# A change to a kernel

A Trainium2 kernel in raw Bass. Each change is traced through the code before it is run; then its result is given, and at the end why.

## The inputs

The reference program's inputs, by name, type and shape:

~~~text
L0_attn_x: float32 [16, 256, 128]
L0_attn_W_qkv: float32 [128, 384]
L0_attn_ln_gamma: float32 [8]
L0_attn_ln_beta: float32 [8]
L0_attn_W_proj: float32 [128, 128]
L0_attn_b_proj: float32 [128]
L0_ffn_Win: float32 [128, 64]
L0_ffn_bin_: float32 [64]
L0_ffn_W1: float32 [64, 16]
L0_ffn_b1: float32 [64, 16]
L0_ffn_W2: float32 [64, 16]
L0_ffn_b2: float32 [64]
L0_ffn_Wout: float32 [64, 128]
L0_ffn_bout: float32 [128]
L1_attn_Wq: float32 [128, 128]
L1_attn_bq: float32 [128]
L1_attn_Wk: float32 [128, 128]
L1_attn_bk: float32 [128]
L1_attn_Wv: float32 [128, 128]
L1_attn_bv: float32 [128]
L1_attn_Wo: float32 [128, 128]
L1_attn_bo: float32 [128]
L1_ffn_gamma: float32 [128]
L1_ffn_beta: float32 [128]
L1_ffn_w_q: float32 [2048, 128]
L1_ffn_keys: float32 [8, 32, 2, 128]
L1_ffn_key_in: float32 [1024, 128]
L1_ffn_key_out: float32 [1024, 128]
~~~

## The kernel

This version passes the check below. Parts that the changes do not touch are left out, as marked.

~~~python
import concourse.bass as bass
from concourse import mybir
from contextlib import ExitStack
import numpy as np
P = 128
D = 128
BATCH, SEQ = 16, 256
T = BATCH * SEQ
NT = T // P
HEADS, HD = 16, 8
WIN = 64
GT = 4
# ... lines 13 to 18 left out
PH, NK, KD, TOPK = 8, 32, 128, 8
# ... lines 20 to 26 left out
def build(nc, A, out):
# ... lines 28 to 32 left out
    with ctx:
# ... lines 34 to 37 left out
        def sems(stage, names):
            return {n: sem(f"{stage}_{n}") for n in names.split()}
# ... lines 40 to 86 left out
        weff = sb("weff", [P, 2 * PH * NK])
        kinT = sb("kinT", [P, NCH, 4, NK])
# ... lines 89 to 93 left out
        def cut(at, *shape):
            n = int(np.prod(shape))
            v = work[:, at:at + n]
            if len(shape) == 2:
                v = v.rearrange("p (a b) -> p a b", b=shape[1])
            if len(shape) == 3:
                v = v.rearrange("p (a b c) -> p a b c", b=shape[1], c=shape[2])
            if len(shape) == 4:
                v = v.rearrange("p (a b c d) -> p a b c d", b=shape[1], c=shape[2], d=shape[3])
            return v, at + n
        bank = [ctx.enter_context(nc.psum_tensor(f"bank{i}", [P, 512], fp32)) for i in range(8)]
        s_x = sem("s_x")
        s_id = sem("s_id")
        s_wf = sem("s_wf")
        s_w = sem("s_w")
        s_out = sem("s_out")
        s_go = sem("s_go")
        s_set = sem("s_set")
        s_setp = sem("s_setp")
        s_ps = sem("s_ps")
        pr = sems("pr", "stat aggr nm ve sd rstd xn tr ev sq")
        ff = sems("ff", "s h hs o cb x")
        L0 = sems("l0", "hm wc xq xv kM qk v sq rsum ln y0 nt rs qn qt qT kT st mx sub ex pt pe pv vb rec on ot oe y cb x")
# ... lines 117 to 123 stand in the diff
        last_x[2] = (L0["x"], NP_)
        last_x[3] = (ff["x"], 2 + 2 * NG)
        last_x[4] = (pk["x"], 1 + NT)
        last_x[5] = (L1["x"], 1 + NP_)
        last_x[6] = (pk["x"], 1 + 2 * NT)
        h_ff, o = cut(0, 2, NJ, GW)
        hsum, _ = cut(o, 2, GW)
        xq0, o = cut(0, 2, 2 * P)
        xv0, o = cut(o, 2, 2 * P)
# ... lines 133 to 153 left out
        m8, o = cut(o, 2, 8)
# ... lines 155 to 157 left out
        ones, o = cut(o, P)
# ... lines 159 to 174 left out
        NPAIR = NT // 2
# ... lines 176 to 185 left out
        top8, o = cut(o, 2, 2 * PH, 8)
        cand, o = cut(o, PH, 20)
        topP = bank[7][:, 0:128].rearrange("p (c r) -> p c r", r=8)
        c8 = bank[7][:, 128:192].rearrange("p (h r) -> p h r", r=8)
        eq1 = bank[7][:, 192:208]
        xrest = bank[7][:, 256:512].rearrange("p (k h) -> p k h", h=PH)
        cz, o = cut(o, 2, PH, 8)
        guard, o = cut(o, PH)
        negT, o = cut(o, 2, PH)
        zsum, o = cut(o, PH)
# ... lines 196 to 202 stand in the diff
        csb, o = cut(o, 2, NE)
        assert o <= 20000, o
        FAR = 1e15
# ... lines 206 to 211 stand in the diff
            return top8[:, par, q * PH:(q + 1) * PH, 0:2].unsqueeze(1).to_broadcast([P, NK, PH, 2])
        def rowblock(par, b):
            return rows5[:, par, b, :].rearrange("p (k h r) -> p k h r", h=PH, r=2)
        keysn, o = cut(20000, 4, P)
        keysT, o = cut(o, 512)
        wqn, o = cut(o, 16, P)
        kinn, o = cut(o, NCH, P)
        block = ctx.enter_context(nc.Block())
        NWF, NW = 14, 28
# ... lines 221 to 226 left out
        def _(sp):
# ... lines 228 to 244 left out
            load_ffn(bout_bc[:, :], A["L0_ffn_bout"].rearrange("(o d) -> o d", o=1).to_broadcast([P, D]))
# ... lines 246 to 269 left out
            for n in range(2 * NT):
                sp.wait_ge(pk["T"], 2 * n + 1)
# ... lines 272 to 280 left out
        def _(pool):
            def add_row(row, done):
                with pool.Fori(0, NG) as g:
                    xg = x_sb[:, bass.ds(g * GT, GT), :]
                    nc.gpsimd.tensor_tensor(xg, xg, row[:, :].unsqueeze(1).to_broadcast([P, GT, D]),
                                            ALU.add).then_inc(done, 1)
            def head_keys_0(s):
                def inside(u):
                    return not isinstance(u, int) or 0 <= u < NP_
                def masked(u, par):
# ... lines 291 to 293 left out
                    pool.sem_inc(s_go, 1)
# ... lines 295 to 310 left out
                def sequence(u, par):
                    masked(u + 2, par)
                    for_qk(u + 4, par)
                    for_v(u + 2, par)
# ... lines 315 to 318 left out
                with pool.Fori(0, NP_ // 2 - 3) as i:
# ... lines 320 to 323 left out
            def values(s):
                nc.gpsimd.tensor_copy(xs1, xT[:, 0:SEQ]).then_inc(s["xs"], 1)
                with pool.Fori(1, NP_) as b:
                    pool.wait_ge(s["qv"], b)
                    nc.gpsimd.tensor_copy(xs1, xT[:, bass.ds(b * SEQ, SEQ)]).then_inc(s["xs"], 1)
            def product_keys(s, f):
                pool.wait_ge(s["bsc"], 2 * f + 2)
                def normed(n, par):
                    base = f * NT
                    if not (f == 0 and isinstance(n, int) and n < 2):
                        pool.wait_ge(s["sim"], base + n - 1)
                    if not (f == 0 and isinstance(n, int) and n < 1):
                        pool.wait_ge(s["zt"], base + n)
                    nc.gpsimd.tensor_copy(xs5, xT[:, bass.ds(n * P, P)]).then_inc(s["xs"], 1)
                    pool.wait_ge(s["xs"], base + n + 1)
                    pool.sem_inc(s_go, 1)
                    nc.gpsimd.tensor_scalar(zT[:, par, :].rearrange("p (c t) -> p t c", c=4),
                                            xs5.rearrange("p (t c) -> p t c", c=4), bna[:, 0:1], bnb[:, 0:1],
                                            ALU.mult, ALU.add).then_inc(s["zt"], 1)
                def combine(m, par, gpar):
                    base = f * NT
                    pool.wait_ge(s["g"], 4 * NPAIR * f + 2 * (m - par) + 4)
                    pool.wait_ge(s["ce"], 2 * (base + m) + 2)
                    if not (f == 0 and isinstance(m, int) and m < 2):
                        pool.wait_ge(s["y"], base + m - 1)
                    pool.sem_inc(s_go, 1)
                    for half in range(2):
                        last = nc.gpsimd.tensor_tensor(
                            cg[:, par, :].rearrange("p (j t) -> p j t", j=NCH)[:, :, half * 64:half * 64 + 64],
# ... lines 353 to 376 stand in the diff
                    for c in range(4):
                        tile(4 * q + c, c % 2, 1 - c // 2)
                for n in range(NT - 4, NT):
                    tile(n, n % 2, 1 - n // 2 % 2, ahead=False)
                combine(NT - 2, 0, 1)
                combine(NT - 1, 1, 1)
            nc.gpsimd.memset(rowsD[:, :, :, :], 0.0).then_inc(pk["dz"], 1)
            pool.sem_inc(pk["cg"], 2)
            for k in range(STAGES):
# ... lines 386 to 399 left out
                if k == 3 or k == 5:
                    pool.wait_ge(pr["ev"], 2 + (k + 1) * NG)
                    product_keys(pk, (k - 3) // 2)
        @block.vector
        def _(dve):
            dve.sem_inc(pk["x"], 1)
            dve.sem_inc(ff["x"], 2)
            dve.sem_inc(L0["sub"], 4)
            dve.sem_inc(L1["x"], 1)
            def setup_ffn():
                dve.wait_ge(s_wf, 16 * NWF)
                nc.vector.tensor_scalar(b1e[:, :], w1c[:, :], bin2[:, 0:1], None, ALU.mult).then_inc(s_set, 1)
                dve.wait_ge(s_set, 1)
                nc.vector.tensor_tensor(b1e[:, :], b1e[:, :], b1c[:, :], ALU.add).then_inc(s_set, 1)
                nc.vector.tensor_copy(b2r[:, :], b2c[:, 0:1].to_broadcast([M_FF, P])).then_inc(s_set, 1)
                for j in range(JPE):
                    nc.vector.tensor_scalar(w2o[:, j, :], wout2[:, :], w2c[:, j:j + 1], None,
                                            ALU.mult).then_inc(s_set, 1)
                dve.wait_ge(s_ps, 1)
                nc.vector.tensor_tensor(ffn_add[:, :], bank[0][:, 0:D], bout_bc[:, :], ALU.add).then_inc(s_set, 1)
                dve.wait_ge(s_set, SET_FFN - 1)
                nc.vector.tensor_scalar(ffn_add[:, :], ffn_add[:, :], 0.5, None, ALU.mult).then_inc(s_set, 1)
            def setup_rest():
                dve.wait_ge(s_w, 16 * NW)
                nc.vector.tensor_reduce(hm8[:, :], hmask[:, :].rearrange("p (g j) -> p j g", j=8), X,
                                        ALU.add).then_inc(L0["hm"], 1)
                nc.vector.tensor_reduce(hm4[:, :], hmask[:, :].rearrange("p (g j) -> p j g", j=4), X,
                                        ALU.add).then_inc(L1["hm"], 1)
                dve.wait_ge(L0["hm"], 1)
                w = wqkv[:, 0:2 * D].rearrange("p (h d) -> p h d", d=HD)
                nc.vector.tensor_reduce(wmean[:, :], w, X, ALU.add).then_inc(L0["wc"], 1)
                nc.vector.memset(epsc[:, :], LN_EPS).then_inc(L0["hm"], 1)
                nc.vector.tensor_scalar(ghalf[:, :], gcol[:, :], -0.5, None, ALU.mult).then_inc(L0["hm"], 1)
                dve.wait_ge(L0["wc"], 1)
                nc.vector.scalar_tensor_tensor(wqk[:, :].rearrange("p (h d) -> p h d", d=HD),
                                               wmean[:, :].unsqueeze(2).to_broadcast([P, 2 * HEADS, HD]), -1.0 / HD, w,
                                               ALU.mult, ALU.add).then_inc(L0["wc"], 1)
                dve.wait_ge(L0["hm"], 3)
                nc.vector.tensor_scalar(gk[:, :], hm8[:, :], ghalf[:, 0:1], None, ALU.mult).then_inc(s_set, 1)
                nc.vector.tensor_scalar(bk[:, :], hm8[:, :], bcol[:, 0:1], None, ALU.mult).then_inc(s_set, 1)
# ... lines 440 to 448 left out
            def statistics(first, count, s, updated):
                dve.wait_ge(s["x"], updated)
                dve.sem_inc(s_go, 1)
# ... lines 452 to 454 left out
            def prep(k):
# ... lines 456 to 460 left out
                dve.wait_ge(s["stat"], (k + 1) * NT)
                even, odd = stats[:, :, 1], stats[:, :, 4]
                nc.vector.tensor_tensor(negmean[:, :], even, odd, ALU.add).then_inc(s["aggr"], 1)
                nc.vector.tensor_tensor(mdiff[:, :], even, odd, ALU.subtract).then_inc(s["aggr"], 1)
                nc.vector.tensor_tensor(vareps[:, :], stats[:, :, 2], stats[:, :, 5], ALU.add).then_inc(s["aggr"], 1)
                dve.wait_ge(s["aggr"], 3 * (k + 1))
                nc.vector.tensor_scalar(negmean[:, :], negmean[:, :], -0.5, None, ALU.mult).then_inc(s["nm"], 1)
                nc.vector.scalar_tensor_tensor(mdiff[:, :], mdiff[:, :], 0.25, mdiff[:, :], ALU.mult,
                                               ALU.mult).then_inc(s["sq"], 1)
                nc.vector.tensor_scalar(vareps[:, :], vareps[:, :], 1.0 / D, LN_EPS, ALU.mult,
                                        ALU.add).then_inc(s["sq"], 1)
                dve.wait_ge(s["sq"], 2 * (k + 1))
                nc.vector.tensor_tensor(vareps[:, :], vareps[:, :], mdiff[:, :], ALU.add).then_inc(s["ve"], 1)
# ... lines 474 to 477 left out
                def feature_statistics(n):
                    dve.wait_ge(s["ev"], 2 + base + n + 1)
                    last = nc.vector.bn_stats(bnst[:, n, :], xT[:, n * GW:(n + 1) * GW])
                    if n == NG - 1:
                        last.then_inc(pk["bst"], 1)
# ... lines 483 to 495 left out
            def ffn(s, f):
                base = f * NG
                def sums(g, par):
                    if not (isinstance(g, int) and g < 2 and f == 0):
                        dve.wait_ge(s["o"], base + g + 1)
                    for i in range(NJ - JPE):
                        j = JPE + i
                        dve.wait_ge(s["h"], NJ * (base + g) + i + 1)
                        if i == 0:
                            nc.vector.tensor_scalar(hsum[:, par, :], h_ff[:, par, j, :], w2c[:, j:j + 1], None,
                                                    ALU.mult).then_inc(s["hs"], 1)
                        else:
                            dve.wait_ge(s["hs"], (NJ - JPE) * (base + g) + i)
                            nc.vector.scalar_tensor_tensor(hsum[:, par, :], h_ff[:, par, j, :], w2c[:, j:j + 1],
                                                           hsum[:, par, :], ALU.mult, ALU.add).then_inc(s["hs"], 1)
# ... lines 511 to 526 left out
            def l0(s):
# ... lines 528 to 535 left out
                def scale(u):
                    if not inside(u):
                        return
                    dve.wait_ge(s["y0"], u + 1)
                    nc.vector.tensor_tensor(step0, root0, root0, ALU.mult).then_inc(s["nt"], 1)
                    dve.wait_ge(s["nt"], 2 * u + 1)
                    nc.vector.scalar_tensor_tensor(step0, var0, LN_EPS, step0, ALU.add, ALU.mult).then_inc(s["nt"], 1)
                    dve.wait_ge(s["nt"], 2 * u + 2)
                    nc.vector.scalar_tensor_tensor(rs0, step0, -3.0, root0, ALU.add, ALU.mult).then_inc(s["rs"], 1)
                    dve.wait_ge(s["rs"], u + 1)
                    nc.vector.tensor_tensor(qn0.rearrange("p a (h d) -> p (a h) d", d=HD),
                                            bank[4][:, :].rearrange("p (h d) -> p h d", d=HD),
                                            rs0.unsqueeze(2).to_broadcast([P, 64, HD]), ALU.mult).then_inc(s["qn"], 1)
# ... lines 549 to 597 left out
                def sequence(u, par):
                    spread(u + 2)
                    normalise(u - 1)
                    scale(u + 2)
                    maxima(u + 1, 0)
                    values(u + 1, 1 - par)
                    less_max(u + 1, 0)
                    maxima(u + 1, 1)
                    less_max(u + 1, 1)
                    update(u - 1)
# ... lines 608 to 618 left out
            def l1(s):
# ... lines 620 to 637 left out
                for half in range(2):
                    nc.vector.tensor_scalar(selT[:, half, :], n2[:, half, :], m8[:, half, rank:rank + 1], None,
                                            ALU.is_ge).then_inc(s["selT"], 1)
                dve.wait_ge(s["str"], 1)
                nc.vector.tensor_copy(sel.rearrange("p a b c -> p (a b c)"), bank[4][:, :]).then_inc(s["sel"], 1)
                nc.vector.memset(ones, 1.0).then_inc(s["sel"], 1)
# ... lines 644 to 651 left out
                for c in range(2):
                    nc.vector.tensor_tensor(rk[:, c, :], bank[c][:, 0:BATCH * HEADS],
                                            sel[:, c, :, :].rearrange("p a b -> p (a b)"), ALU.mult).then_inc(s["mr"], 1)
                dve.wait_ge(s["mr"], 4 * (rounds - 1) + 4)
                for c in range(2):
                    nc.vector.tensor_scalar(rk[:, c, :], rk[:, c, :], -1.0, None, ALU.add).then_inc(s["rk"], 1)
                def inside(b):
                    return not isinstance(b, int) or 0 <= b < NP_
                def project(b, par):
# ... lines 661 to 664 left out
                    nc.vector.tensor_tensor(Qn, qv[:, :, 0, :], bq_bc[:, :].unsqueeze(1).to_broadcast([P, 2, D]),
                                            ALU.add).then_inc(s["Qn"], 1)
# ... lines 667 to 686 left out
                def gathered(b):
# ... lines 688 to 690 left out
                    nc.vector.scalar_tensor_tensor(
# ... lines 692 to 694 left out
                        ALU.mult, ALU.mult).then_inc(s["QM"], 1)
                def maximum(b, i):
                    if not inside(b):
                        return
                    dve.wait_ge(s["sc"], 4 * b + i + 1)
# ... lines 700 to 714 left out
                def normalise(b):
# ... lines 716 to 722 left out
                    nc.vector.tensor_tensor(rec1, rec1, vmask[:, :].unsqueeze(1).to_broadcast([P, PAIRS, 2]),
                                            ALU.mult).then_inc(s["rec"], 1)
                    dve.wait_ge(s["rec"], 2 * b + 2)
                    nc.vector.tensor_tensor(O1[:, :, 0:2 * HD].rearrange("p g (r d) -> p g r d", r=2),
                                            ov[:, :, :, 0:HD], rec1.unsqueeze(3).to_broadcast([P, PAIRS, 2, HD]),
                                            ALU.mult).then_inc(s["on"], 1)
                def update(b):
# ... lines 730 to 733 left out
                    nc.vector.tensor_tensor(xu, bank[0][:, 0:2 * P], xu, ALU.add).then_inc(s["x"], 1)
                    statistics(2 * b, 2, s, b + 2)
                def sequence(b, par):
                    maximum(b, 1)
                    maximum(b, 0)
                    slots_3(b, par)
                    normalise(b - 1)
                    maximum(b, 3)
                    maximum(b, 2)
                    evacuate(b, 1)
                    evacuate(b, 0)
                    gathered(b + 1)
                    one_hot(b + 2, par)
                    update(b - 1)
                    project(b + 2, par)
# ... lines 749 to 754 left out
                with dve.Fori(0, NP_ // 2 - 2) as i:
# ... lines 756 to 759 left out
            def product_keys(s, f):
                base = f * NT
                dve.wait_ge(s["bst"], f + 1)
                nc.vector.bn_aggr(bnmv, bnst.rearrange("p a b -> p (a b)")).then_inc(s["bag"], 1)
                dve.wait_ge(s["bag"], f + 1)
                nc.vector.tensor_scalar(bnve, bnmv[:, 1:2], LN_EPS, None, ALU.add).then_inc(s["bve"], 1)
                dve.wait_ge(s["bsd"], f + 1)
                nc.vector.reciprocal(bnrs, bnsd).then_inc(s["brs"], 1)
                dve.wait_ge(s["brs"], 2 * f + 1)
                nc.vector.tensor_tensor(bna, pg[:, :], bnrs, ALU.mult).then_inc(s["bsc"], 1)
                dve.wait_ge(s["bsc"], 2 * f + 1)
                nc.vector.tensor_tensor(bnrs, bnmv[:, 0:1], bna, ALU.mult).then_inc(s["brs"], 1)
                dve.wait_ge(s["brs"], 2 * f + 2)
# ... lines 773 to 778 stand in the diff
                    last.then_inc(s["m8"], 1)
                    dve.wait_ge(s["m8"], base + n + 1)
                    nc.vector.tensor_copy(topP, top8[:, par, :, :]).then_inc(s["tp"], 1)
                    nc.vector.tensor_tensor(xmask, keyed(par, 0),
                                            top8[:, par, 0:PH, 1].unsqueeze(1).to_broadcast([P, NK, PH]),
                                            ALU.is_ge).then_inc(s["xm"], 1)
                    dve.wait_ge(s["tp"], base + n + 1)
                    x8, y8 = top8[:, par, 0:PH, :], topP[:, PH:2 * PH, :]
                    def rank_sums(at, a, na, b, nb):
                        m = max(na, nb)
                        xa = x8[:, :, a:a + na].to_broadcast([P, PH, m]) if na < m else x8[:, :, a:a + na]
                        yb = y8[:, :, b:b + nb].to_broadcast([P, PH, m]) if nb < m else y8[:, :, b:b + nb]
                        return nc.vector.tensor_tensor(cand[:, :, at:at + m], xa, yb, ALU.add)
# ... lines 792 to 794 left out
                    rank_sums(18, 2, 2, 1, 1).then_inc(s["cand"], 1)
                    nc.vector.tensor_tensor(eq1, top8[:, par, :, 1], topP[:, :, 0],
                                            ALU.is_equal).then_inc(s["eq"], 1)
                    dve.wait_ge(s["cand"], base + n + 1)
                    dve.sem_inc(s_go, 1)
                    for h in range(PH):
                        last = nc.vector.max(c8[:, h, :], cand[:, h, :])
                    last.then_inc(s["c8"], 1)
                    dve.wait_ge(s["eq"], base + n + 1)
# ... lines 804 to 814 stand in the diff
                        dve.wait_ge(s["tok"], 2 * (base + n) - 2)
                    for q in (1, 0):
                        nc.vector.transpose(rowsT[:, par, q, :],
                                            rows5[:, par, 2 * q:2 * q + 2, :].rearrange("p b (k e) -> p k b e", e=16)
                                            ).then_inc(s["T"], 1)
                def back(n, par):
                    again = not (f == 0 and isinstance(n, int) and n < 2)
                    dve.wait_ge(s["gd"], base + n + 1)
                    nc.vector.scalar_tensor_tensor(negT[:, par, :], c8[:, :, 7], -1.0, guard, ALU.mult,
                                                   ALU.min).then_inc(s["nt"], 1)
# ... lines 825 to 839 stand in the diff
                                            ALU.is_equal).then_inc(s["O"], 1)
                    dve.wait_ge(s["ez"], base + n + 1)
                    nc.vector.tensor_reduce(zsum, cz[:, par, :, :], X, ALU.add).then_inc(s["z"], 1)
                    dve.wait_ge(s["z"], base + n + 1)
                    nc.vector.reciprocal(rz[:, par, :], zsum).then_inc(s["rz"], 1)
                def update(m, par):
                    dve.wait_ge(s["y"], base + m + 1)
                    xm = x_sb[:, bass.ds(m, 1), :].rearrange("p a b -> p (a b)")
                    nc.vector.scalar_tensor_tensor(xm, bank[6][:, par * D:(par + 1) * D], 0.5, xm, ALU.mult,
                                                   ALU.add).then_inc(s["x"], 1)
                    if f == 0:
                        statistics(m, 1, s, m + 2)
                def tile(i, par, ahead=True, done=True):
                    if ahead:
                        front(i + 2, par)
                    turn(i, par)
                    if ahead:
# ... lines 857 to 864 left out
                with dve.Fori(1, NPAIR - 1) as p:
                    tile(2 * p, 0)
                    tile(2 * p + 1, 1)
                tile(NT - 2, 0, ahead=False)
                tile(NT - 1, 1, ahead=False)
                update(NT - 2, 0)
                update(NT - 1, 1)
# ... lines 872 to 886 left out
        def _(act):
            def prep(k):
# ... lines 889 to 891 left out
                with act.Fori(0, NG // 2) as i:
                    for par in range(2):
                        n = 2 * i + par
                        act.wait_ge(s["tr"], base + n + 3)
                        nc.scalar.activation(xT[:, bass.ds(n * GW, GW)], bank[6 + par][:, :],
                                             ACT.Copy).then_inc(s["ev"], 1)
            def ffn(s, f):
                base = f * NG
                with act.Fori(0, NG // 2) as i:
                    for par in range(2):
# ... lines 902 to 904 left out
                        for j in list(range(JPE, NJ)) + list(range(JPE)):
                            nc.scalar.activation(h_ff[:, par, j, :], bank[2 + par][:, :], ACT.Relu,
                                                 bias=b1e[:, j:j + 1], scale=w1c[:, j:j + 1]).then_inc(s["h"], 1)
            def l0(s):
                def inside(u):
                    return not isinstance(u, int) or 0 <= u < NP_
                def squares(u):
# ... lines 912 to 914 left out
                    nc.scalar.activation(sq0, bank[4][:, :], ACT.Square, scale=HD ** -0.5).then_inc(s["sq"], 1)
                def roots(u):
# ... lines 917 to 919 left out
                    nc.scalar.activation(ln0, var0, ACT.Ln, bias=epsc[:, 0:1]).then_inc(s["ln"], 1)
                    act.wait_ge(s["ln"], u + 1)
                    nc.scalar.activation(root0, ln0, ACT.Exp, scale=-0.5).then_inc(s["y0"], 1)
                def outputs(u):
# ... lines 924 to 926 left out
                    nc.scalar.activation(oT0, bank[7][:, 0:2 * P], ACT.Copy).then_inc(s["oe"], 1)
                def keys(u):
# ... lines 929 to 933 left out
                    nc.scalar.activation(kR0, bank[4][:, 2 * P:4 * P], ACT.Copy).then_inc(s["kT"], 1)
                def queries(u, par):
                    if not inside(u):
                        return
                    nc.scalar.activation(qT0[:, par, :], bank[4][:, 0:2 * P], ACT.Identity, bias=bcol[:, 0:1],
                                         scale=ghalf[:, 0:1]).then_inc(s["qT"], 1)
                def exponential(u, t, hh):
# ... lines 941 to 943 left out
                    nc.scalar.activation(E0[:, t, hh, :], E0[:, t, hh, :], ACT.Exp).then_inc(s["ex"], 1)
                def evacuate(u, t, hh):
# ... lines 946 to 949 left out
                    nc.scalar.activation(PT0[:, at:at + 4, :].rearrange("p a b -> p (a b)"),
                                         bank[5 + hh][:, :], ACT.Copy).then_inc(s["pe"], 1)
                def sequence(u, par):
                    exponential(u, 0, 0)
                    squares(u + 2)
                    exponential(u, 0, 1)
                    roots(u + 2)
                    exponential(u, 1, 0)
                    evacuate(u, 0, 0)
                    outputs(u - 1)
                    exponential(u, 1, 1)
                    evacuate(u, 0, 1)
                    evacuate(u, 1, 0)
                    keys(u + 2)
                    queries(u + 2, par)
                    evacuate(u, 1, 1)
# ... lines 966 to 973 left out
            def l1(s):
                with act.Fori(0, NP_ // 2) as i:
                    for par in range(2):
                        act.wait_ge(s["pq"], 2 * i + par + 1)
                        act.wait_ge(s["sq_used"], 2 * i + par + 1)
                        nc.scalar.activation(sq1[:, par, :], bank[par][:, 0:SEQ], ACT.Square,
                                             bias=bqc[:, 0:1]).then_inc(s["psq"], 1)
                def inside(b):
                    return not isinstance(b, int) or 0 <= b < NP_
                def keys(b):
# ... lines 984 to 988 left out
                    nc.scalar.activation(kT1, bank[6][:, SEQ:2 * SEQ], ACT.Identity,
                                         bias=bkc[:, 0:1]).then_inc(s["kT"], 1)
                def exponentials(b, i, order):
                    if not inside(b):
                        return
                    act.wait_ge(s["mx"], 4 * b + order + 1)
                    for g in range(2 * i, 2 * i + 2):
                        last = nc.scalar.activation(E1[:, g, :], bank[i][:, (g % 2) * SEQ:(g % 2 + 1) * SEQ],
                                                    ACT.Exp, bias=mx1[:, g:g + 1])
                    last.then_inc(s["ex"], 1)
                def slots(b, par, i, order):
# ... lines 1000 to 1002 left out
                    nc.scalar.activation(ST1[:, par, 2 * i:2 * i + 2, :].rearrange("p a b -> p (a b)"),
                                         bank[4 + i % 2][:, :], ACT.Copy).then_inc(s["sTa"], 1)
                def evacuate(b, i, order):
# ... lines 1006 to 1008 left out
                    nc.scalar.activation(PT1[:, 2 * i:2 * i + 2, :, :].rearrange("p a b c -> p (a b c)"),
                                         bank[4 + i % 2][:, :], ACT.Copy).then_inc(s["pea"], 1)
                def weighed(b):
# ... lines 1012 to 1014 left out
                    nc.scalar.activation(OT1, bank[6][:, 0:2 * P], ACT.Copy).then_inc(s["oc"], 1)
                def outputs(b):
# ... lines 1017 to 1019 left out
                    nc.scalar.activation(oT1.rearrange("p a b -> p (a b)"), bank[7][:, 0:2 * P],
                                         ACT.Copy).then_inc(s["oe"], 1)
                def sequence(b, par):
                    weighed(b - 1)
                    slots(b, par, 0, 1)
                    exponentials(b, 1, 0)
                    slots(b, par, 2, 3)
                    exponentials(b, 0, 1)
                    exponentials(b, 3, 2)
                    exponentials(b, 2, 3)
                    keys(b + 1)
                    outputs(b - 1)
                    evacuate(b, 3, 2)
                    evacuate(b, 2, 3)
                    slots(b + 1, 1 - par, 1, 0)
                sequence(-1, 1)
                sequence(0, 0)
                with act.Fori(0, NP_ // 2 - 2) as i:
                    sequence(2 * i + 1, 1)
                    sequence(2 * i + 2, 0)
                for b in range(NP_ - 3, NP_ + 1):
                    sequence(b, b % 2)
            def product_keys(s, f):
# ... lines 1043 to 1052 stand in the diff
                    for h in range(PH):
                        last = nc.scalar.activation(both[:, :, :, h, :], both[:, :, :, h, :], ACT.Exp,
                                                    bias=negT[:, par, h:h + 1])
                    last.then_inc(s["E"], 1)
                def scale(n, par):
                    act.wait_ge(s["rz"], base + n + 1)
                    act.sem_inc(s_go, 1)
                    ones = rows5[:, par, 0:4:3, :].rearrange("p b (k h r) -> p b k h r", h=PH, r=2)
                    for h in range(PH):
                        last = nc.scalar.activation(ones[:, :, :, h, :], ones[:, :, :, h, :], ACT.Copy,
                                                    scale=rz[:, par, h:h + 1])
                    last.then_inc(s["Os"], 1)
                def gelu(p, gpar, u):
                    unit = 4 * (f * NPAIR + p) + u
                    act.wait_ge(s["o"], unit + 1)
                    if not (f == 0 and isinstance(p, int) and p < 2):
                        act.wait_ge(s["cg"], 2 * (f * NPAIR + p))
                    act.sem_inc(s_go, 1)
                    nc.scalar.activation(G5[:, gpar, :, 2 * u:2 * u + 2, :].rearrange("p x j t -> p j x t"),
                                         bank[4 + u % 2][:, :].rearrange("p (j x t) -> p j x t", j=2, x=4),
                                         ACT.Gelu).then_inc(s["g"], 1)
                def evacuate(m, par):
                    act.wait_ge(s["cg"], base + m + 1)
                    for half in range(2):
                        act.wait_ge(s["tok"], 2 * (base + m) + half + 1)
# ... lines 1078 to 1088 stand in the diff
                    scale(2 * p + 3, 1)
                    if now:
# ... lines 1091 to 1101 stand in the diff
            act.sem_inc(pr["ev"], 2)
            for k in range(STAGES):
                prep(k)
                if k == 0:
                    act.wait_ge(s_set, 2)
                if k in (0, 2):
                    ffn(ff, k // 2)
                if k == 1:
                    l0(L0)
                if k == 4:
                    l1(L1)
                if k in (3, 5):
                    product_keys(pk, (k - 3) // 2)
        @block.tensor
        def _(pe):
# ... lines 1117 to 1131 left out
            def fold_keys():
                pe.wait_ge(s_set, SET_KEYS)
                kv = keysT.rearrange("p (h k q) -> p q h k", h=PH, q=2)
# ... lines 1135 to 1185 left out
            def l0(s):
# ... lines 1187 to 1199 left out
                def values(u, par):
# ... lines 1201 to 1203 left out
                    pe.wait_ge(s["qn"], min(u + 2, NP_) if isinstance(u, int) else u + 2)
# ... lines 1205 to 1221 left out
                def scores(u, par, t):
# ... lines 1223 to 1227 left out
                    pe.sem_inc(s_go, 1)
# ... lines 1229 to 1279 left out
                def sequence(u, par):
                    scores(u + 1, 1 - par, 0)
                    turn(u, 0, 0)
                    turn(u, 0, 1)
                    turn_outputs(u - 1)
                    values(u + 1, 1 - par)
                    scores(u + 1, 1 - par, 1)
                    turn(u, 1, 0)
                    turn_qk(u + 2)
                    weigh(u, par, 0)
                    turn(u, 1, 1)
                    outputs(u - 1)
                    project(u + 3, 1 - par)
                    weigh(u, par, 1)
# ... lines 1294 to 1301 left out
            def l1(s):
# ... lines 1303 to 1362 left out
                def scores(b):
# ... lines 1364 to 1369 left out
                    pe.sem_inc(s_go, 1)
                    for l in range(2):
                        for g in range(4):
# ... lines 1373 to 1375 left out
                            if l:
                                mm.then_inc(s["sc"], 1)
# ... lines 1378 to 1437 left out
                def scatter(b, par):
# ... lines 1439 to 1443 left out
                    pe.wait_ge(s["vb"], min(b + 4, NP_ + 1) if isinstance(b, int) else b + 4)
# ... lines 1445 to 1461 left out
                def sequence(b, par):
                    weigh(b - 1, 1 - par)
                    scores(b)
                    turn_slots(b, par, 0)
                    turn_slots(b, par, 3)
                    turn_slots(b, par, 2)
                    turn_back(b - 1)
                    gather(b + 1, 1 - par)
                    turn(b, 1, 0)
                    turn(b, 0, 1)
                    scatter(b - 1, 1 - par)
                    turn(b, 3, 2)
                    turn(b, 2, 3)
                    outputs(b - 1)
                    project(b + 2)
                    turn_slots(b + 1, 1 - par, 1)
                sequence(-2, 0)
                sequence(-1, 1)
                sequence(0, 0)
                with pe.Fori(0, NP_ // 2 - 2) as i:
                    sequence(2 * i + 1, 1)
                    sequence(2 * i + 2, 0)
                for b in range(NP_ - 3, NP_ + 1):
                    sequence(b, b % 2)
            def product_keys(s, f):
                base = f * NT
                def similarities(p, par):
# ... lines 1489 to 1494 stand in the diff
                def experts(p, u):
                    unit = 4 * (f * NPAIR + p) + u
                    if not (f == 0 and isinstance(p, int) and p == 0 and u < 2):
                        pe.wait_ge(s["g"], unit - 1)
                    pe.sem_inc(s_go, 1)
                    for j in range(2):
                        last = nc.tensor.matmul(bank[4 + u % 2][:, j * 2 * P:(j + 1) * 2 * P],
                                                kinT[:, 2 * u + j, :, :].rearrange("p c i -> p (c i)"),
                                                xT[:, bass.ds(p * 2 * P, 2 * P)],
                                                start=True, stop=True)
                    last.then_inc(s["o"], 1)
                def products(n, par, pair):
                    pe.wait_ge(s["T"], 2 * (base + n) + 2)
                    pe.wait_ge(pk_dm[par], 64 * (f * NPAIR + pair) + 64)
                    xrows = rowsT[:, par, 0, :].rearrange("p (k t) -> p t k", t=32)
                    yrows = rowsD[:, par, :, :].rearrange("p c (k j t) -> p k t c j", k=4, t=32)
                    for half in range(2):
                        if not (f == 0 and isinstance(n, int) and n == 0):
                            pe.wait_ge(s["ce"], 2 * (base + n) - 1 + half)
                        pe.sem_inc(s_go, 1)
                        for t in range(16 * half, 16 * half + 16):
                            for k in range(4):
                                last = nc.tensor.matmul(
                                    bank[2 + half][k * NK:(k + 1) * NK, :]
                                    .rearrange("p (j t c) -> p t c j", j=NCH, t=16)[:, t % 16, :, :],
                                    xrows[:, t, :], yrows[:, k, t, :, :], start=True, stop=True)
                        last.then_inc(s["tok"], 1)
                def outputs(m, par):
                    pe.wait_ge(s["x"], base + m + 1)
                    pe.wait_ge(s["cg"], base + m + 3)
                    pe.sem_inc(s_go, 1)
                    for j in range(NCH):
                        last = nc.tensor.matmul(bank[6][:, par * D:(par + 1) * D],
                                                cg[:, par, j * P:(j + 1) * P],
                                                kout[:, j, :], start=(j == 0), stop=(j == NCH - 1))
                    last.then_inc(s["y"], 1)
# ... lines 1531 to 1536 stand in the diff
                    products(2 * p, 0, p)
# ... lines 1538 to 1547 stand in the diff
                pe.wait_ge(s["dz"], 1)
                similarities(0, 0)
                similarities(0, 1)
                experts(0, 0)
                experts(0, 1)
                similarities(1, 0)
                similarities(1, 1)
                experts(0, 2)
                experts(0, 3)
                sequence(0, before=False)
                with pe.Fori(1, NPAIR - 2) as p:
                    sequence(p)
                sequence(NPAIR - 2, ahead=1)
                sequence(NPAIR - 1, ahead=0)
                outputs(NT - 2, 0)
                outputs(NT - 1, 1)
            pe.sem_inc(pr["tr"], 2)
            pe.sem_inc(ff["o"], 2)
            pe.sem_inc(L1["sq_used"], 2)
            for k in range(STAGES):
# ... lines 1568 to 1577 left out
                if k in (3, 5):
                    product_keys(pk, (k - 3) // 2)
# ... lines 1580 to 1609 left out
~~~

## The check

Each version is built for the chip and then run in the instruction-level simulator with its race detector on. The run must end, and the outputs must be finite and agree with the reference within bounds. A version can fail by a data race, a semaphore race, a deadlock, NaN or inf, wrong values, a read of memory that it has not written, or a refusal by the build. The simulator fills memory that was never written with NaN and refuses most reads of bytes that still belong to an earlier tile.

## Change 1, to the kernel above

~~~diff
--- before.py
+++ after.py
@@ -117,7 +117,7 @@
         L1 = sems("l1", "hm sq_used pq psq pn nc mr selT str sel rk rm xs S qv k Qn vb vz kT g QM sc mx ex sT sTa sTv pt "
                         "pea pev pv oc bk rec oz on sca oe y cb x")
         pk = sems("pk", "bst bag bve bsd brs bsc xs zt sim m8 cand eq xm c8 fx xp gd nt sr cz ez z rz O E Os W T "
-                        "tok o g cg y x dz ce tp wm")
+                        "tok o g cg y x dz ce tp sc")
         pk_dm = [sem("pk_dm0"), sem("pk_dm1")]
         last_x = {0: (s_x, 16 * NG)}
         last_x[1] = (ff["x"], 2 + NG)
@@ -196,7 +196,8 @@
         rz, o = cut(o, 2, PH)
         xmask, o = cut(o, NK, PH)
         rows5, o = cut(o, 2, 4, 512)
-        wmask, o = cut(o, 2 * 512)
+        ysb, o = cut(o, 2, 256)
+        xrest5, o = cut(o, 2, 256)
         rowsT, o = cut(o, 2, 2, NE)
         G5, o = cut(o, 2, 4, NCH, P // 2)
         cg, o = cut(o, 2, NE)
@@ -206,6 +207,8 @@
         SPREAD = 60.0
         def keyed(par, q):
             return bank[par][:, q * 256:(q + 1) * 256].rearrange("p (h k) -> p k h", h=PH)
+        def in_order(hk):
+            return hk.rearrange("p (h k) -> p k h", h=PH)
         def twice(kh):
             return kh.unsqueeze(3).to_broadcast([P, NK, PH, 2])
         def best2(par, q):
@@ -353,24 +356,29 @@
                             csb[:, par, 512 * half:512 * (half + 1)].rearrange("p (j t) -> p j t", j=NCH),
                             G5[:, gpar, 2 * par + half, :, :], ALU.mult)
                     last.then_inc(s["cg"], 1)
-                def threshold(n, par):
+                def sums(n, par):
                     base = f * NT
-                    both = rows5[:, par, 1:3, :].rearrange("p a b -> p (a b)")
-                    pool.wait_ge(s["E"], base + n + 1)
-                    if not (f == 0 and isinstance(n, int) and n < 1):
-                        pool.wait_ge(s["W"], base + n)
-                    pool.sem_inc(s_go, 1)
-                    nc.gpsimd.tensor_scalar(wmask, both, 1.0 - 5e-7, None, ALU.is_ge).then_inc(s["wm"], 1)
-                    pool.wait_ge(s["wm"], base + n + 1)
-                    nc.gpsimd.tensor_tensor(both, both, wmask, ALU.mult).then_inc(s["W"], 1)
+                    pool.wait_ge(s["sc"], base + n + 1)
+                    pool.wait_ge(s["fx"], base + n + 1)
+                    if not (f == 0 and isinstance(n, int) and n < 2):
+                        pool.wait_ge(s["T"], 2 * (base + n) - 2)
+                    nc.gpsimd.tensor_tensor(rowblock(par, 2), twice(in_order(ysb[:, par, :])), best2(par, 0),
+                                            ALU.add).then_inc(s["sr"], 1)
+                    pool.wait_ge(s["xp"], base + n + 1)
+                    nc.gpsimd.tensor_tensor(rowblock(par, 1), twice(in_order(xrest5[:, par, :])), best2(par, 1),
+                                            ALU.add).then_inc(s["sr"], 1)
                 def tile(n, par, gpar, ahead=True):
-                    threshold(n, par)
+                    if not (isinstance(n, int) and n >= NT - 2):
+                        sums(n + 2, par)
                     if not (isinstance(n, int) and n < 2):
                         combine(n - 2, par, gpar)
                     if ahead:
                         normed(n + 4, par)
-                for n in range(4):
-                    normed(n, n % 2)
+                for n in range(2):
+                    normed(n, n)
+                for n in range(2):
+                    sums(n, n)
+                    normed(n + 2, n)
                 for n in range(4):
                     tile(n, n % 2, 0)
                 with pool.Fori(1, NPAIR // 2 - 1) as q:
@@ -773,6 +781,9 @@
                 nc.vector.tensor_tensor(bnb, pb_[:, :], bnrs, ALU.subtract).then_inc(s["bsc"], 1)
                 def front(n, par):
                     dve.wait_ge(s["sim"], base + n + 1)
+                    dve.wait_ge(s["sc"], base + n + 1)
+                    if not (f == 0 and isinstance(n, int) and n < 2):
+                        dve.wait_ge(s["sr"], 2 * (base + n) - 2)
                     dve.sem_inc(s_go, 1)
                     for c in range(2 * PH):
                         last = nc.vector.max(top8[:, par, c, :], bank[par][:, c * NK:(c + 1) * NK])
@@ -804,11 +815,14 @@
                     dve.wait_ge(s["xm"], base + n + 1)
                     nc.vector.scalar_tensor_tensor(top8[:, par, :, 1], eq1, -FAR, top8[:, par, :, 1], ALU.mult,
                                                    ALU.add).then_inc(s["fx"], 1)
-                    nc.vector.scalar_tensor_tensor(xrest, xmask, -FAR, keyed(par, 0), ALU.mult,
+                    nc.vector.scalar_tensor_tensor(in_order(xrest5[:, par, :]), xmask, -FAR, keyed(par, 0), ALU.mult,
                                                    ALU.add).then_inc(s["xp"], 1)
                     dve.wait_ge(s["c8"], base + n + 1)
                     nc.vector.tensor_scalar(guard, c8[:, :, 0], -1.0, SPREAD, ALU.mult, ALU.add).then_inc(s["gd"], 1)
                 def turn(n, par):
+                    dve.wait_ge(s["E"], base + n + 1)
+                    both = rows5[:, par, 1:3, :].rearrange("p a b -> p (a b)")
+                    nc.vector.scalar_tensor_tensor(both, both, 1.0 - 5e-7, both, ALU.is_ge, ALU.mult).then_inc(s["W"], 1)
                     dve.wait_ge(s["W"], base + n + 1)
                     dve.wait_ge(s["Os"], base + n + 1)
                     if not (f == 0 and isinstance(n, int) and n < 2):
@@ -825,15 +839,9 @@
                     dve.wait_ge(s["nt"], base + n + 1)
                     nc.vector.tensor_tensor(cz[:, par, :, :], c8, negT[:, par, :].unsqueeze(2).to_broadcast([P, PH, 8]),
                                             ALU.add).then_inc(s["cz"], 1)
-                    dve.wait_ge(s["fx"], base + n + 1)
-                    if again:
-                        dve.wait_ge(s["T"], 2 * (base + n) - 3)
-                    nc.vector.tensor_tensor(rowblock(par, 2), twice(keyed(par, 1)), best2(par, 0),
-                                            ALU.add).then_inc(s["sr"], 1)
                     if again:
                         dve.wait_ge(s["T"], 2 * (base + n) - 2)
-                    dve.wait_ge(s["xp"], base + n + 1)
-                    nc.vector.tensor_tensor(rowblock(par, 1), twice(xrest), best2(par, 1), ALU.add).then_inc(s["sr"], 1)
+                    dve.wait_ge(s["fx"], base + n + 1)
                     nc.vector.tensor_tensor(rowblock(par, 0), twice(keyed(par, 0)), best2(par, 0),
                                             ALU.is_equal).then_inc(s["O"], 1)
                     nc.vector.tensor_tensor(rowblock(par, 3), twice(keyed(par, 1)), best2(par, 1),
@@ -1043,10 +1051,16 @@
                 base = f * NT
                 act.wait_ge(s["bve"], f + 1)
                 nc.scalar.activation(bnsd, bnve, ACT.Sqrt).then_inc(s["bsd"], 1)
-                def exponentials(n, par):
+                def similarities(n, par):
+                    act.wait_ge(s["sim"], base + n + 1)
+                    if not (f == 0 and isinstance(n, int) and n < 2):
+                        act.wait_ge(s["sr"], 2 * (base + n) - 3)
+                    nc.scalar.activation(ysb[:, par, :], bank[par][:, 256:512], ACT.Copy).then_inc(s["sc"], 1)
+                def chosen(n, par):
                     act.wait_ge(s["cz"], base + n + 1)
                     flat = cz[:, par, :, :].rearrange("p h k -> p (h k)")
                     nc.scalar.activation(flat, flat, ACT.Exp).then_inc(s["ez"], 1)
+                def exponentials(n, par):
                     act.wait_ge(s["sr"], 2 * (base + n) + 2)
                     act.sem_inc(s_go, 1)
                     both = rows5[:, par, 1:3, :].rearrange("p b (k h r) -> p b k h r", h=PH, r=2)
@@ -1078,11 +1092,16 @@
                         act.sem_inc(s_go, 1)
                         nc.scalar.activation(csb[:, par, 512 * half:512 * (half + 1)], bank[2 + half][:, :],
                                              ACT.Copy).then_inc(s["ce"], 1)
-                def sequence(p, gpar, now=True):
+                def sequence(p, gpar, now=True, ahead=True):
+                    chosen(2 * p + 2, 0)
+                    similarities(2 * p + 3, 1)
                     exponentials(2 * p + 2, 0)
                     if now:
                         evacuate(2 * p, 0)
                     scale(2 * p + 2, 0)
+                    if ahead:
+                        similarities(2 * p + 4, 0)
+                    chosen(2 * p + 3, 1)
                     exponentials(2 * p + 3, 1)
                     gelu(p + 1, gpar, 0)
                     gelu(p + 1, gpar, 1)
@@ -1091,11 +1110,14 @@
                         evacuate(2 * p + 1, 1)
                     gelu(p + 1, gpar, 2)
                     gelu(p + 1, gpar, 3)
+                similarities(0, 0)
                 sequence(-1, 0, now=False)
                 sequence(0, 1)
-                with act.Fori(0, NPAIR // 2 - 1) as i:
+                with act.Fori(0, NPAIR // 2 - 2) as i:
                     sequence(2 * i + 1, 0)
                     sequence(2 * i + 2, 1)
+                sequence(NPAIR - 3, 0)
+                sequence(NPAIR - 2, 1, ahead=False)
                 evacuate(NT - 2, 0)
                 evacuate(NT - 1, 1)
             act.sem_inc(L0["pe"], 2)
@@ -1489,6 +1511,7 @@
                     pe.wait_ge(s["zt"], base + 2 * p + par + 1)
                     if not (f == 0 and isinstance(p, int) and p == 0):
                         pe.wait_ge(s["O"], 2 * (base + 2 * p + par) - 2)
+                        pe.wait_ge(s["sc"], base + 2 * p + par - 1)
                     pe.sem_inc(s_go, 1)
                     nc.tensor.matmul(bank[par][:, :], zT[:, par, :], weff[:, :], start=True,
                                      stop=True).then_inc(s["sim"], 1)
@@ -1531,6 +1554,8 @@
                 def sequence(p, before=True, ahead=2):
                     if before:
                         outputs(2 * p - 2, 0)
+                    if ahead == 2:
+                        similarities(p + 2, 0)
                     if ahead:
                         experts(p + 1, 0)
                         experts(p + 1, 1)
@@ -1538,10 +1563,8 @@
                     if before:
                         outputs(2 * p - 1, 1)
                     if ahead == 2:
-                        similarities(p + 2, 0)
+                        similarities(p + 2, 1)
                     products(2 * p + 1, 1, p)
-                    if ahead == 2:
-                        similarities(p + 2, 1)
                     if ahead:
                         experts(p + 1, 2)
                         experts(p + 1, 3)
~~~

### Trace

1. Hunks in order.
 - `pk` loses `wm` and gains `sc`.
 - `wmask` (1024 elements) is replaced by `ysb` and `xrest5` (512 each), so later offsets are unchanged.
 - `in_order` views 256 contiguous elements as k,h.
 - Pool: `threshold` goes and `sums` comes, writing `rows5` blocks 2 and 1 and raising `sr`. The Pool prologue is reordered.
 - DVE `front` waits `sc` and `sr`, and `xrest5` takes the place of PSUM `xrest`.
 - DVE `turn` does the threshold and raises `W`. `back` loses both sums.
 - ACT gains `similarities` (bank[par] to `ysb`, `sc`) and `chosen`, split from `exponentials`. The sequences are re-cut.
 - PE `similarities` gains an `sc` wait, and its two calls move earlier.

2. Operands. Does Pool touch PSUM? The Trainium skill forbids it. `sums` reads `ysb`, `xrest5` and `top8` and writes `rows5`, all cut from `work`, which also holds Pool's `cg`. The patterns are [P, NK, PH, 2], three free dims, the shapes the removed DVE adds carried. In `turn`, `scalar_tensor_tensor(both, both, 1.0 - 5e-7, both, ALU.is_ge, ALU.mult)` gives (v>=c)*v, equal to mask times value. Legal and equal.

3. Bank 0/1 collisions. The skill says that two engines' accesses to one bank and quadrant at once collide, read with read included. ACT reads `bank[par][:, 256:512]` after `sim >= base+n+1`. DVE `front(n)` also waits `sc >= base+n+1`, so all its reads of that bank follow the copy. The next writer, PE tile n, waits `O >= 2(base+n)-2`, both O of n-2, and `sc >= base+n-1`, the copy of n-2. For n=2: O>=2, sc>=1. For n=31: O>=60, sc>=30. The last DVE reads of the bank are the two O instructions, on a strict FIFO. Ordered.

4. `ysb[par]` reuse. ACT for n waits `sr >= 2(base+n)-3`, the first sum of n-2. That is exactly the sum that reads `ysb`. n=2: sr>=1. The skip covers literal 0 and 1 in f=0 only; f=1, n=0 asks 61, the first sum of tile 30. Pool reads `ysb` after `sc >= base+n+1`. Both directions are closed.

5. `xrest5[par]` and `top8[par]`. `front(n)` waits `sr >= 2(base+n)-2`, so both sums of n-2 are done before DVE overwrites either. Pool reads `top8` after `fx >= base+n+1`, the last write of the tile to it, and `xrest5` after `xp`. DVE's own O reads of n-2 are covered by the `sim` wait of `front(n)`, since PE raises `sim` for tile n only after waiting for both O of n-2. Closed.

6. `rows5` blocks 1 and 2. `sums(n)` waits `T >= 2(base+n)-2`, both transposes of n-2. Before those, DVE waits `W`, and before `W` it waits `E`; so ACT's in-place exponentials of n-2 are also finished. ACT `exponentials(n)` waits `sr >= 2(base+n)+2`, both sums of n. `turn(n)` waits E(n), and then its own W(n) before the transposes. O writes blocks 0 and 3, disjoint from Pool's. Closed.

7. Waits lost with removed blocks. `back` loses `T >= 2n-3` and `xp`: the sums that needed them moved to Pool, which waits for both. O keeps `T >= 2n-2` and `fx`. `exponentials` loses its `cz` wait, but `chosen(n)` precedes it on ACT and cz(n) implies negT(n). Is `negT[par]` overwritten early? `back(n+2)` follows `turn(n)`, which waits E(n). The removed Pool wait on W guarded `wmask`, which is gone.

8. ACT trips. `similarities(0,0)`; sequence(-1) copies tiles 1 and 2, sequence(0) 3 and 4. The Fori runs i=0..5, sequences 1..12, copying up to 28. Then 13 copies 29 and 30, and 14 with `ahead=False` copies 31. gpar is 0 for odd and 1 for even p, as in the old loop. Each tile is copied once.

9. Pool trips. sums 0 and 1 run in the prologue; tiles 0..3 do sums 2..5; the loop q=1..6 covers tiles 4..27, sums 6..29; literal 28 and 29 do 30 and 31; 30 and 31 are skipped. `normed` covers 0..3, 4..7, 8..31. Per f, `sr` gains 64 and `sc` 32, matching base.

10. Start-up deadlock? ACT: copy 0, `chosen(0)` (needs cz(0)), copy 1. `front(1)` needs sc>=2, so DVE must run `back(0)` before `front(1)`. The DVE prologue is in lines 857 to 864, left out, so this order is not shown. With front(0), back(0), front(1), back(1) the chain runs: copy 0, front(0), cz(0), ez(0), copy 1, sums(0), exp(0), rz(0), scale(0). PE tile 2 needs O(0), sc>=1 and normed(2), which follows sums(0). Copy 2 then precedes `chosen(1)`, so `back(1)` gets ez(1) and front(2) gets sc>=3. Nothing printed blocks.

11. Middle trip p: does the earlier PE call close a cycle? `similarities(p+2,0)` (tile 2p+4) now precedes `products(2p)` and needs O(2p+2), sc(2p+2), normed(2p+4).
 - O(2p+2) follows turn(2p), needing E(2p) and Os(2p) from ACT sequence p-1 and tok of 2p-2 from PE sequence p-1.
 - normed(2p+4) follows sums(2p+2) and combine(2p-2), whose ce(2p-2) is in ACT sequence p-1.
 - None needs products(2p).

12. `similarities(p+2,1)` (tile 2p+5) precedes `products(2p+1)` and needs O(2p+3), sc(2p+3) and normed(2p+5).
 - Copy 2p+3 on ACT follows only `chosen(2p+2)`, ahead of `evacuate(2p)`.
 - front(2p+3) follows update(2p-2), fed by `outputs(2p-2,0)` at the head of PE sequence p.
 - normed(2p+5) follows sums(2p+3), which needs T(2p+1), hence tok of 2p-1, and combine(2p-1), whose ce comes from ACT sequence p-1.
 - `outputs(2p-1,1)` needs that same combine and update(2p-2).
 - The O instructions precede `back`'s `ez` wait, so `chosen(2p+3)` behind `evacuate(2p)` does not hold O(2p+3). No cycle.

13. Stage edges. `ysb` is first written by ACT after sim, which follows zt, bsc and the feature statistics of all xT, hence the former stage's x updates. The last `ysb` read, sums(31), leads through sr, E, W, T, tok and y to x before the next stage reuses `work`. In f=1 the first PE call asks sc>=31, already met.

14. Values. The copy keeps fp32 and each add has the same two operands as before; the threshold constant is the same. Did moving the add to Pool change rounding? The skill gives elementwise Pool work in fp32, so c8 and the sums should still match to within 5e-7.

15. Weighing. The riskiest new access is ACT's read of bank[par] beside DVE's reads and PE's overwrite, closed by `dve.wait_ge(s["sc"], base + n + 1)` and PE's `sc` wait. The one residue is the unseen DVE prologue order, which could only give a deadlock. The printed lines show no fault, so the forecast is a pass.

Verdict before the run: it passes the check (chance of passing: 79 in 100).

### Result

The version passed the check.

## Why change 1 passed

A near version failed with a data race:

~~~text
PsumBankConflict: PSUM bank conflict (core 0): DVE READ(bank0) and the earlier Activation READ(bank0) both use PSUM bank 0, partitions 0-31, and nothing orders them: the earlier instruction is Activation instruction #390 and engine DVE is only synchronized with Activation instructions through #389.
Prior Instruction I-4544 : ACT Activation wait:S[pk_sim]>=1 out=[dt.float32@work_set+5384:[[26000, 128], [1, 256]]] in=[dt.float32@bank0_set+256:[[512, 128], [1, 256]], 0, 1, 0] func=ActivationFunctionType.Copy  update:S[pk_sc]++1
Current Instruction I-2663 : DVE Max out=[dt.float32@work_set+440:[[26000, 128], [1, 8]]] in=[dt.float32@bank0_set:[[512, 128], [1, 32]]] 
~~~

From that version to this one (the hunks that bear on the fault; 10 others are left out):

~~~diff
--- before.py
+++ after.py
@@ -797,4 +782,5 @@
                 def front(n, par):
                     dve.wait_ge(s["sim"], base + n + 1)
+                    dve.wait_ge(s["sc"], base + n + 1)
                     if not (f == 0 and isinstance(n, int) and n < 2):
                         dve.wait_ge(s["sr"], 2 * (base + n) - 2)
~~~

The riskiest new access is ACT's copy in `similarities`, which reads `bank[par][:, 256:512]` after `sim`. DVE's `front` waits for the same `sim` and reads the same bank with `nc.vector.max`. Different columns do not help: the Trainium skill's PSUM page says two engines on one bank and 32-partition quadrant at once collide, reads against reads included. The version holds through `dve.wait_ge(s["sc"], base + n + 1)` in `front`: every DVE read of tile n's bank follows the copy that raises `sc`. The overwrite is held by PE's `pe.wait_ge(s["sc"], base + 2 * p + par - 1)` beside its `O` wait.

The near version differs in many places, but its `front` waits only for `sim` and `sr`, and the diff adds that one `sc` line. Its message names exactly this pair. I-4544 is the ACT Copy with `wait:S[pk_sim]>=1`, reading `bank0_set+256` and updating `pk_sc`. I-2663 is a DVE Max on `bank0_set`. DVE was "only synchronized with Activation instructions through #389", and the copy is #390. The rule comes from the skill page, and the message agrees with it. On the chip this is not run; the page reports an error and mostly wrong data for colliding readers.

The trace in hindsight. The forecast was right, and step 3 decided it: it named the bank pair and the `sc` wait that the near version lacks. Its counts hold when recomputed: n=2 gives O>=2, sc>=1; n=31 gives O>=60, sc>=30. Also right are 61 for `ysb` in f=1, sequences 1 to 12 on ACT, and tiles 4 to 27 on Pool.

Step 15 is false in "The one residue is the unseen DVE prologue order". Steps 7, 11 and 12 also rest on where `back` or `update` stands among the calls of `tile`, and that rest of `tile` is left out too. Step 10 assumed the prologue order and said so.

The pass settles, for the simulator, the deadlock doubts of steps 10 to 12; on the rounding doubt of step 14 it shows only that any difference left the outputs within bounds.

To carry over. When a change gives a second engine a read of a PSUM bank, check that every other engine's read of that bank and quadrant, at other columns too, is ordered with it, one way or the other; sharing the producer's semaphore does not order the two readers.
